# A change to a kernel

A Trainium2 kernel in raw Bass. Each change is traced through the code before it is run; then its result is given, and at the end why.

## The kernel

This version passes the check below.

~~~python
from contextlib import ExitStack
import concourse.bass as bass
from concourse import mybir
P = 128
F32 = mybir.dt.float32
U32 = mybir.dt.uint32
ALU = mybir.AluOpType
ACT = mybir.ActivationFunctionType
N_FEAT = 32
DEPTH = 256
HALVES = DEPTH // P
N_DENSE = 16
QUADS = P // 4
GROUP = 8
GROUPS = QUADS // GROUP
PAIRS = N_FEAT // 2
SLOTS = 8
K_TILES = 5
LATE = 24 * 16
CORNERS = LATE + 8 * 16
CORNER = 8 * 8
def pair_rows():
    def row(m, i):
        return i * (2 * N_FEAT - i - 1) // 2 + (m - i - 1) if i < m else -1
    rows = [row(m, i) for m in range(8, 32) for i in range(16)]
    rows += [row(m, i) for m in range(24, 32) for i in range(16, 32)]
    for corner in (0, 16):
        rows += [row(corner + m, corner + i) for m in range(8) for i in range(8)]
    n_pairs = N_FEAT * (N_FEAT - 1) // 2
    for c in range(N_DENSE):
        rows[CORNERS + CORNER * (c // 8) + c % 8] = n_pairs + c
    assert sorted(r for r in rows if r >= 0) == list(range(n_pairs + N_DENSE))
    return rows
def build(nc, ids, dense, tables, w1, b1, w2, b2, w3, y):
    batch = dense.shape[0]
    TILES = batch // P
    H1, H2 = w1.shape[2], w2.shape[1]
    M1, M2 = H1 // P, H2 // P
    with ExitStack() as ctx:
        def sb(name, shape, dt=F32):
            return ctx.enter_context(nc.sbuf_tensor(name, shape, dt))
        def ps(name, shape):
            return ctx.enter_context(nc.psum_tensor(name, shape, F32))
        def sem(name):
            return ctx.enter_context(nc.semaphore(name))
        ids_sb = [sb(f"ids_sb{k}", [P, N_FEAT], U32) for k in range(2)]
        X = sb("X", [P, N_FEAT, DEPTH])
        XT = [sb(f"XT{k}", [P, HALVES, P, N_FEAT]) for k in range(2)]
        Z = sb("Z", [P, N_FEAT, QUADS])
        T = sb("T", [P, N_FEAT, N_FEAT])
        C = sb("C", [P, K_TILES * P])
        TT = sb("TT", [P, K_TILES, P])
        h1 = sb("h1", [P, M1, P])
        h2 = sb("h2", [P, M2, P])
        y_sb = sb("y_sb", [1, batch])
        dense_sb = sb("dense_sb", [P, TILES, N_DENSE])
        w1_sb = sb("w1_sb", [P, K_TILES, H1])
        w2_sb = sb("w2_sb", [P, M1, H2])
        w3_sb = sb("w3_sb", [P, M2])
        b1_sb = sb("b1_sb", [P, M1])
        b2_sb = sb("b2_sb", [P, M2])
        ident = sb("ident", [P, P])
        xt_ps = [ps(f"xt_ps{k}", [P, 2, HALVES, P]) for k in range(2)]
        dots_ps = [ps(f"dots_ps{k}", [P, GROUP, P]) for k in range(2)]
        bank_a = ps("bank_a", [P, 4, P])
        bank_b = ps("bank_b", [P, 4, P])
        banks = [bank_a, bank_b]
        ids_landed = [sem(f"ids_landed{k}") for k in range(2)]
        gathered = [sem(f"gathered{f}") for f in range(N_FEAT)]
        dense_landed = sem("dense_landed")
        w1_landed = sem("w1_landed")
        w2_landed = sem("w2_landed")
        small_landed = sem("small_landed")
        ident_zeroed = sem("ident_zeroed")
        ident_ready = sem("ident_ready")
        ids_waited = sem("ids_waited")
        slots_waited = sem("slots_waited")
        turned = sem("turned")
        xt_by_dve = sem("xt_by_dve")
        xt_by_act = sem("xt_by_act")
        dots_done = sem("dots_done")
        z_by_dve = sem("z_by_dve")
        z_by_act = sem("z_by_act")
        z_turned = sem("z_turned")
        c_by_act = sem("c_by_act")
        c_turned = sem("c_turned")
        tt_by_dve = sem("tt_by_dve")
        tt_by_act = sem("tt_by_act")
        h1_summed = sem("h1_summed")
        h1_ready = sem("h1_ready")
        h2_summed = sem("h2_summed")
        h2_ready = sem("h2_ready")
        y_summed = sem("y_summed")
        y_ready = sem("y_ready")
        y_stored = sem("y_stored")
        y_q = y_sb[:, :].rearrange("o (t q j) -> o t j q", q=QUADS, j=4)
        ids_tiles = ids.bitcast(U32).rearrange("(t p) f -> t p f", p=P)
        block = ctx.enter_context(nc.Block())
        @block.sync
        def _(sp):
            def load_ids(t, k):
                sp.dma_start(ids_sb[k][:, :], ids_tiles[t]).then_inc(ids_landed[k], 16)
            load_ids(0, 0)
            load_ids(1, 1)
            dense_q = dense.rearrange("(t q j) c -> j q t c", j=4, q=QUADS)
            for j in range(4):
                sp.dma_start(dense_sb[32 * j:32 * j + 32, :, :], dense_q[j]).then_inc(dense_landed, 16)
            sp.dma_start(w1_sb[:, :, :], w1.rearrange("k p n -> p k n")).then_inc(w1_landed, 16)
            sp.dma_start(w2_sb[:, :, :], w2.rearrange("(k p) n -> p k n", p=P)).then_inc(w2_landed, 16)
            sp.dma_start(b1_sb[:, :], b1).then_inc(small_landed, 16)
            sp.dma_start(b2_sb[:, :], b2).then_inc(small_landed, 16)
            sp.dma_start(w3_sb[:, :], w3).then_inc(small_landed, 16)
            with sp.Fori(1, TILES // 2) as i:
                for k in range(2):
                    sp.wait_ge(turned, PAIRS * (2 * i + k - 1))
                    sp.dma_start(ids_sb[k][:, :], ids_tiles[2 * i + k]).then_inc(ids_landed[k], 16)
            sp.wait_ge(y_ready, TILES)
            sp.dma_start(y.rearrange("b o -> o b"), y_sb[:, :]).then_inc(y_stored, 16)
            sp.wait_ge(y_stored, 16)
        @block.gpsimd
        def _(pool):
            def gather_tile(t, k, first=False):
                pool.wait_ge(ids_landed[k], 8 * (t - k) + 16)
                pool.sem_inc(ids_waited, 1)
                for f in range(N_FEAT):
                    if not first and f % SLOTS == 0:
                        pool.wait_ge(turned, PAIRS * (t - 1) + (f + SLOTS) // 2)
                        pool.sem_inc(slots_waited, 1)
                    pool.indirect_dma_start(
                        X[:, f, :], None, tables[f], bass.IndirectOffsetOnAxis(ids_sb[k][:, f:f + 1], 0)
                    ).then_inc(gathered[f], 16)
            gather_tile(0, 0, first=True)
            pool.memset(ident[:, :], 0.0).then_inc(ident_zeroed, 1)
            pool.wait_ge(ident_zeroed, 1)
            pool.affine_select(out=ident[:, :], in_=ident[:, :], compare_op=ALU.not_equal, fill=1.0,
                               base=0, pattern=[[-1, P]], channel_multiplier=1).then_inc(ident_ready, 1)
            with pool.Fori(1, TILES // 2) as i:
                gather_tile(2 * i - 1, 1)
                gather_tile(2 * i, 0)
            gather_tile(TILES - 1, 1)
        @block.tensor
        def _(pe):
            def turn_pair(t, pair, first=False):
                if not (first and pair < 2):
                    pe.wait_ge((xt_by_dve, xt_by_act)[pair % 2], PAIRS // 2 * t + pair // 2)
                for e in range(2):
                    f = 2 * pair + e
                    pe.wait_ge(gathered[f], 16 * (t + 1))
                    for h in range(HALVES):
                        last = pe.transpose(xt_ps[pair % 2][:, e, h, :], X[:, f, h * P:(h + 1) * P], ident[:, :])
                last.then_inc(turned, 1)
            def dots_of(u, k, quad, first=False):
                if quad == 0:
                    pe.wait_ge(xt_by_dve, PAIRS // 2 * (u + 1))
                    pe.wait_ge(xt_by_act, PAIRS // 2 * (u + 1))
                g = quad // GROUP
                if quad % GROUP == 0 and not (first and g < 2):
                    pe.wait_ge(z_by_dve, GROUPS * u + g - 1)
                    pe.wait_ge(z_by_act, GROUPS * u + g - 1)
                for h in range(HALVES):
                    rows = XT[k][:, h, 4 * quad:4 * quad + 4, :].rearrange("p j f -> p (j f)")
                    last = pe.matmul(dots_ps[g % 2][:, quad % GROUP, :], rows, rows,
                                     start=(h == 0), stop=(h == HALVES - 1))
                if quad % GROUP == GROUP - 1:
                    last.then_inc(dots_done, 1)
            def layers(u, first=False):
                pe.wait_ge(c_by_act, u + 1)
                if not first:
                    pe.wait_ge(y_ready, u)
                for n in range(K_TILES):
                    out = bank_a[:, n, :] if n < 4 else bank_b[:, 0, :]
                    last = pe.transpose(out, C[:, n * P:(n + 1) * P], ident[:, :])
                last.then_inc(c_turned, 1)
                if first:
                    pe.wait_ge(w1_landed, 16)
                pe.wait_ge(tt_by_dve, u + 1)
                pe.wait_ge(tt_by_act, u + 1)
                for m in range(M1):
                    if m >= 2:
                        pe.wait_ge(h1_ready, M1 * u + m - 1)
                    for k in range(K_TILES):
                        last = pe.matmul(banks[m % 2][:, m, :], w1_sb[:, k, m * P:(m + 1) * P], TT[:, k, :],
                                         start=(k == 0), stop=(k == K_TILES - 1))
                    last.then_inc(h1_summed, 1)
                if first:
                    pe.wait_ge(w2_landed, 16)
                pe.wait_ge(h1_ready, M1 * (u + 1))
                for m in range(M2):
                    for k in range(M1):
                        last = pe.matmul(banks[m % 2][:, m, :], w2_sb[:, k, m * P:(m + 1) * P], h1[:, k, :],
                                         start=(k == 0), stop=(k == M1 - 1))
                    last.then_inc(h2_summed, 1)
                if first:
                    pe.wait_ge(small_landed, 48)
                pe.wait_ge(h2_ready, M2 * (u + 1))
                for k in range(M2):
                    last = pe.matmul(bank_a[0:1, 3, :], w3_sb[:, k:k + 1], h2[:, k, :],
                                     start=(k == 0), stop=(k == M2 - 1))
                last.then_inc(y_summed, 1)
            def tile_step(t, k, first=False):
                for pair in range(PAIRS):
                    turn_pair(t, pair)
                    dots_of(t - 1, k, 2 * pair, first)
                    dots_of(t - 1, k, 2 * pair + 1, first)
                layers(t - 1, first)
            pe.wait_ge(ident_ready, 1)
            for pair in range(PAIRS):
                turn_pair(0, pair, first=True)
            tile_step(1, 0, first=True)
            with pe.Fori(1, TILES // 2) as i:
                tile_step(2 * i, 1)
                tile_step(2 * i + 1, 0)
            for quad in range(QUADS):
                dots_of(TILES - 1, 1, quad)
            layers(TILES - 1)
        def copy_dots(engine_copy, g, j):
            lanes = slice(32 * j, 32 * j + 32)
            src = dots_ps[g % 2][lanes, :, 32 * j:32 * j + 32]
            dst = Z[lanes, :, g * GROUP:(g + 1) * GROUP].rearrange("p m q -> p q m")
            return engine_copy(dst, src)
        def copy_turned(engine_copy, k, pair):
            dst = XT[k][:, :, :, 2 * pair:2 * pair + 2].rearrange("p h b e -> p e h b")
            return engine_copy(dst, xt_ps[pair % 2][:, :, :, :])
        @block.vector
        def _(dve):
            def copy(dst, src):
                return dve.tensor_copy(dst, src)
            def even_pair(t, k, pair, early=False):
                dve.wait_ge(turned, PAIRS * t + pair + 1)
                if pair == 0 and not early:
                    dve.wait_ge(dots_done, GROUPS * (t - 1))
                copy_turned(copy, k, pair).then_inc(xt_by_dve, 1)
            def dots_group(u, g):
                dve.wait_ge(dots_done, GROUPS * u + g + 1)
                copy_dots(copy, g, 0)
                copy_dots(copy, g, 1).then_inc(z_by_dve, 1)
            def operand(u, first=False):
                dve.wait_ge(z_by_dve, GROUPS * (u + 1))
                dve.wait_ge(z_by_act, GROUPS * (u + 1))
                if not first:
                    dve.wait_ge(c_by_act, u)
                dve.transpose(T[:, :, :], Z[:, :, :]).then_inc(z_turned, 1)
                dve.wait_ge(c_turned, u + 1)
                dve.tensor_copy(TT[:, 0:4, :], bank_a[:, :, :]).then_inc(tt_by_dve, 1)
            def tile_step(t, k, early=False):
                for pair in range(0, PAIRS, 2):
                    even_pair(t, k, pair, early)
                    if pair % 4 == 2:
                        dots_group(t - 1, pair // 4)
                operand(t - 1, early)
            for pair in range(0, PAIRS, 2):
                even_pair(0, 0, pair, early=True)
            tile_step(1, 1, early=True)
            with dve.Fori(1, TILES // 2) as i:
                tile_step(2 * i, 0)
                tile_step(2 * i + 1, 1)
            for g in range(GROUPS):
                dots_group(TILES - 1, g)
            operand(TILES - 1)
        @block.scalar
        def _(act):
            def copy(dst, src):
                return act.activation(dst, src, ACT.Copy)
            def odd_pair(t, k, pair, early=False):
                act.wait_ge(turned, PAIRS * t + pair + 1)
                if pair == 1 and not early:
                    act.wait_ge(dots_done, GROUPS * (t - 1))
                copy_turned(copy, k, pair).then_inc(xt_by_act, 1)
            def dots_group(u, g, first=False):
                act.wait_ge(dots_done, GROUPS * u + g + 1)
                if g == 0 and not first:
                    act.wait_ge(z_turned, u)
                copy_dots(copy, g, 2)
                copy_dots(copy, g, 3).then_inc(z_by_act, 1)
            def layers(u, first=False):
                corners = C[:, CORNERS:].rearrange("p (a m i) -> p a m i", a=2, i=8)
                if first:
                    act.wait_ge(dense_landed, 64)
                else:
                    act.wait_ge(c_turned, u)
                copy(corners[:, :, 0, :], dense_sb[:, u, :].rearrange("p (a c) -> p a c", a=2))
                act.wait_ge(z_turned, u + 1)
                copy(C[:, 0:LATE].rearrange("p (m i) -> p m i", i=16), T[:, 8:32, 0:16])
                copy(C[:, LATE:CORNERS].rearrange("p (m i) -> p m i", i=16), T[:, 24:32, 16:32])
                copy(corners[:, 0, 1:8, :], T[:, 1:8, 0:8])
                copy(corners[:, 1, 1:8, :], T[:, 17:24, 16:24]).then_inc(c_by_act, 1)
                act.wait_ge(c_turned, u + 1)
                copy(TT[:, 4, :], bank_b[:, 0, :]).then_inc(tt_by_act, 1)
                if first:
                    act.wait_ge(small_landed, 48)
                for m in range(M1):
                    act.wait_ge(h1_summed, M1 * u + m + 1)
                    act.activation(h1[:, m, :], banks[m % 2][:, m, :], ACT.Relu, bias=b1_sb[:, m:m + 1]).then_inc(h1_ready, 1)
                for m in range(M2):
                    act.wait_ge(h2_summed, M2 * u + m + 1)
                    act.activation(h2[:, m, :], banks[m % 2][:, m, :], ACT.Relu, bias=b2_sb[:, m:m + 1]).then_inc(h2_ready, 1)
                act.wait_ge(y_summed, u + 1)
                copy(y_q[:, u, :, :], bank_a[0:1, 3, :].rearrange("o (j q) -> o j q", j=4)).then_inc(y_ready, 1)
            def tile_step(t, k, first=False):
                for pair in range(1, PAIRS, 2):
                    odd_pair(t, k, pair, first)
                    if pair % 4 == 3:
                        dots_group(t - 1, pair // 4, first)
                layers(t - 1, first)
            for pair in range(1, PAIRS, 2):
                odd_pair(0, 0, pair, early=True)
            tile_step(1, 1, first=True)
            with act.Fori(1, TILES // 2) as i:
                tile_step(2 * i, 0)
                tile_step(2 * i + 1, 1)
            for g in range(GROUPS):
                dots_group(TILES - 1, g)
            layers(TILES - 1)
def kernel(**inputs):
    import numpy as np
    import concourse.bacc as bacc
    from concourse.bass_utils import run_bass_kernel_spmd
    nc = bacc.Bacc("TRN2", target_bir_lowering=False, num_devices=1)
    arrays = {}
    def given(name, a):
        a = np.ascontiguousarray(a)
        arrays[name] = a
        return nc.dram_tensor(name, a.shape, mybir.dt.from_np(a.dtype), kind="ExternalInput").ap()
    w_top1 = np.asarray(inputs["W_top1"])
    w1 = np.zeros((K_TILES * P, w_top1.shape[1]), w_top1.dtype)
    rows = np.array(pair_rows())
    w1[rows >= 0] = w_top1[rows[rows >= 0]]
    ids = given("ids", inputs["ids"])
    dense = given("dense_ctx", inputs["dense_ctx"])
    tables = [given(f"tbl_{f}", inputs[f"tbl_{f}"]) for f in range(N_FEAT)]
    w1 = given("w1", w1.reshape(K_TILES, P, -1))
    b1 = given("b1", np.asarray(inputs["b_top1"]).reshape(-1, P).T)
    w2 = given("w2", inputs["W_top2"])
    b2 = given("b2", np.asarray(inputs["b_top2"]).reshape(-1, P).T)
    w3 = given("w3", np.asarray(inputs["W_top3"]).reshape(-1, P).T)
    y = nc.dram_tensor("y", (dense.shape[0], 1), F32, kind="ExternalOutput").ap()
    build(nc, ids, dense, tables, w1, b1, w2, b2, w3, y)
    result = run_bass_kernel_spmd(nc, [arrays], core_ids=[0])
    return result.results[0]["y"]
~~~

## The check

Each version is built for the chip and then run in the instruction-level simulator with its race detector on. The run must end, and the outputs must be finite and agree with the reference within bounds. A version can fail by a data race, a semaphore race, a deadlock, NaN or inf, wrong values, a read of memory that it has not written, or a refusal by the build. The simulator fills memory that was never written with NaN and refuses most reads of bytes that still belong to an earlier tile.

## Change 1, to the kernel above

~~~diff
--- before.py
+++ after.py
@@ -84,6 +84,7 @@
         z_turned = sem("z_turned")
         c_by_act = sem("c_by_act")
         c_turned = sem("c_turned")
+        banks_free = sem("banks_free")
         tt_by_dve = sem("tt_by_dve")
         tt_by_act = sem("tt_by_act")
         h1_summed = sem("h1_summed")
@@ -91,7 +92,6 @@
         h2_summed = sem("h2_summed")
         h2_ready = sem("h2_ready")
         y_summed = sem("y_summed")
-        y_ready = sem("y_ready")
         y_stored = sem("y_stored")
         y_q = y_sb[:, :].rearrange("o (t q j) -> o t j q", q=QUADS, j=4)
         ids_tiles = ids.bitcast(U32).rearrange("(t p) f -> t p f", p=P)
@@ -114,7 +114,7 @@
                 for k in range(2):
                     sp.wait_ge(turned, PAIRS * (2 * i + k - 1))
                     sp.dma_start(ids_sb[k][:, :], ids_tiles[2 * i + k]).then_inc(ids_landed[k], 16)
-            sp.wait_ge(y_ready, TILES)
+            sp.wait_ge(banks_free, TILES + 1)
             sp.dma_start(y.rearrange("b o -> o b"), y_sb[:, :]).then_inc(y_stored, 16)
             sp.wait_ge(y_stored, 16)
         @block.gpsimd
@@ -129,11 +129,11 @@
                     pool.indirect_dma_start(
                         X[:, f, :], None, tables[f], bass.IndirectOffsetOnAxis(ids_sb[k][:, f:f + 1], 0)
                     ).then_inc(gathered[f], 16)
-            gather_tile(0, 0, first=True)
             pool.memset(ident[:, :], 0.0).then_inc(ident_zeroed, 1)
             pool.wait_ge(ident_zeroed, 1)
             pool.affine_select(out=ident[:, :], in_=ident[:, :], compare_op=ALU.not_equal, fill=1.0,
                                base=0, pattern=[[-1, P]], channel_multiplier=1).then_inc(ident_ready, 1)
+            gather_tile(0, 0, first=True)
             with pool.Fori(1, TILES // 2) as i:
                 gather_tile(2 * i - 1, 1)
                 gather_tile(2 * i, 0)
@@ -163,56 +163,72 @@
                                      start=(h == 0), stop=(h == HALVES - 1))
                 if quad % GROUP == GROUP - 1:
                     last.then_inc(dots_done, 1)
-            def layers(u, first=False):
-                pe.wait_ge(c_by_act, u + 1)
-                if not first:
-                    pe.wait_ge(y_ready, u)
+            def turn_c(u):
+                pe.wait_ge(c_by_act, u + 2)
+                pe.wait_ge(banks_free, u + 1)
                 for n in range(K_TILES):
                     out = bank_a[:, n, :] if n < 4 else bank_b[:, 0, :]
                     last = pe.transpose(out, C[:, n * P:(n + 1) * P], ident[:, :])
                 last.then_inc(c_turned, 1)
-                if first:
-                    pe.wait_ge(w1_landed, 16)
-                pe.wait_ge(tt_by_dve, u + 1)
-                pe.wait_ge(tt_by_act, u + 1)
-                for m in range(M1):
+            def layer1(u, chunks):
+                for m in chunks:
+                    if m == 0:
+                        pe.wait_ge(tt_by_dve, u + 1)
+                        pe.wait_ge(tt_by_act, u + 1)
                     if m >= 2:
                         pe.wait_ge(h1_ready, M1 * u + m - 1)
                     for k in range(K_TILES):
                         last = pe.matmul(banks[m % 2][:, m, :], w1_sb[:, k, m * P:(m + 1) * P], TT[:, k, :],
                                          start=(k == 0), stop=(k == K_TILES - 1))
                     last.then_inc(h1_summed, 1)
-                if first:
-                    pe.wait_ge(w2_landed, 16)
+            def layer2(u):
                 pe.wait_ge(h1_ready, M1 * (u + 1))
                 for m in range(M2):
                     for k in range(M1):
                         last = pe.matmul(banks[m % 2][:, m, :], w2_sb[:, k, m * P:(m + 1) * P], h1[:, k, :],
                                          start=(k == 0), stop=(k == M1 - 1))
                     last.then_inc(h2_summed, 1)
-                if first:
-                    pe.wait_ge(small_landed, 48)
+            def layer3(u):
                 pe.wait_ge(h2_ready, M2 * (u + 1))
                 for k in range(M2):
                     last = pe.matmul(bank_a[0:1, 3, :], w3_sb[:, k:k + 1], h2[:, k, :],
                                      start=(k == 0), stop=(k == M2 - 1))
                 last.then_inc(y_summed, 1)
-            def tile_step(t, k, first=False):
+            def layers_after(pair, u):
+                if pair == 4:
+                    turn_c(u)
+                if pair in (6, 7, 8, 9):
+                    layer1(u, [pair - 6])
+                if pair == 12:
+                    layer2(u)
+                if pair == 14:
+                    layer3(u)
+            def tile_step(t, k, layered=True):
                 for pair in range(PAIRS):
                     turn_pair(t, pair)
-                    dots_of(t - 1, k, 2 * pair, first)
-                    dots_of(t - 1, k, 2 * pair + 1, first)
-                layers(t - 1, first)
+                    dots_of(t - 1, k, 2 * pair, not layered)
+                    dots_of(t - 1, k, 2 * pair + 1, not layered)
+                    if layered:
+                        layers_after(pair, t - 2)
+            pe.sem_inc(c_turned, 1)
             pe.wait_ge(ident_ready, 1)
             for pair in range(PAIRS):
                 turn_pair(0, pair, first=True)
-            tile_step(1, 0, first=True)
+            tile_step(1, 0, layered=False)
+            pe.wait_ge(w1_landed, 16)
+            pe.wait_ge(w2_landed, 16)
+            pe.wait_ge(small_landed, 48)
             with pe.Fori(1, TILES // 2) as i:
                 tile_step(2 * i, 1)
                 tile_step(2 * i + 1, 0)
-            for quad in range(QUADS):
-                dots_of(TILES - 1, 1, quad)
-            layers(TILES - 1)
+            for pair in range(PAIRS):
+                dots_of(TILES - 1, 1, 2 * pair)
+                dots_of(TILES - 1, 1, 2 * pair + 1)
+                layers_after(pair, TILES - 2)
+            turn_c(TILES - 1)
+            layer1(TILES - 1, range(M1))
+            layer2(TILES - 1)
+            layer3(TILES - 1)
         def copy_dots(engine_copy, g, j):
             lanes = slice(32 * j, 32 * j + 32)
             src = dots_ps[g % 2][lanes, :, 32 * j:32 * j + 32]
@@ -234,28 +250,35 @@
                 dve.wait_ge(dots_done, GROUPS * u + g + 1)
                 copy_dots(copy, g, 0)
                 copy_dots(copy, g, 1).then_inc(z_by_dve, 1)
-            def operand(u, first=False):
+            def turn_z(u):
                 dve.wait_ge(z_by_dve, GROUPS * (u + 1))
                 dve.wait_ge(z_by_act, GROUPS * (u + 1))
-                if not first:
-                    dve.wait_ge(c_by_act, u)
+                dve.wait_ge(c_by_act, u + 1)
                 dve.transpose(T[:, :, :], Z[:, :, :]).then_inc(z_turned, 1)
-                dve.wait_ge(c_turned, u + 1)
+            def operand(u):
+                dve.wait_ge(c_turned, u + 2)
                 dve.tensor_copy(TT[:, 0:4, :], bank_a[:, :, :]).then_inc(tt_by_dve, 1)
-            def tile_step(t, k, early=False):
+            def tile_step(t, k, layered=True):
                 for pair in range(0, PAIRS, 2):
-                    even_pair(t, k, pair, early)
+                    even_pair(t, k, pair, not layered)
+                    if layered and pair == 0:
+                        turn_z(t - 2)
+                    if layered and pair == 4:
+                        operand(t - 2)
                     if pair % 4 == 2:
                         dots_group(t - 1, pair // 4)
-                operand(t - 1, early)
             for pair in range(0, PAIRS, 2):
                 even_pair(0, 0, pair, early=True)
-            tile_step(1, 1, early=True)
+            tile_step(1, 1, layered=False)
             with dve.Fori(1, TILES // 2) as i:
                 tile_step(2 * i, 0)
                 tile_step(2 * i + 1, 1)
-            for g in range(GROUPS):
+            turn_z(TILES - 2)
+            dots_group(TILES - 1, 0)
+            operand(TILES - 2)
+            for g in range(1, GROUPS):
                 dots_group(TILES - 1, g)
+            turn_z(TILES - 1)
             operand(TILES - 1)
         @block.scalar
         def _(act):
@@ -272,45 +295,70 @@
                     act.wait_ge(z_turned, u)
                 copy_dots(copy, g, 2)
                 copy_dots(copy, g, 3).then_inc(z_by_act, 1)
-            def layers(u, first=False):
+            def pick(u):
                 corners = C[:, CORNERS:].rearrange("p (a m i) -> p a m i", a=2, i=8)
-                if first:
-                    act.wait_ge(dense_landed, 64)
-                else:
-                    act.wait_ge(c_turned, u)
+                act.wait_ge(c_turned, u + 1)
                 copy(corners[:, :, 0, :], dense_sb[:, u, :].rearrange("p (a c) -> p a c", a=2))
                 act.wait_ge(z_turned, u + 1)
                 copy(C[:, 0:LATE].rearrange("p (m i) -> p m i", i=16), T[:, 8:32, 0:16])
                 copy(C[:, LATE:CORNERS].rearrange("p (m i) -> p m i", i=16), T[:, 24:32, 16:32])
                 copy(corners[:, 0, 1:8, :], T[:, 1:8, 0:8])
                 copy(corners[:, 1, 1:8, :], T[:, 17:24, 16:24]).then_inc(c_by_act, 1)
-                act.wait_ge(c_turned, u + 1)
+            def operand(u):
+                act.wait_ge(c_turned, u + 2)
                 copy(TT[:, 4, :], bank_b[:, 0, :]).then_inc(tt_by_act, 1)
-                if first:
-                    act.wait_ge(small_landed, 48)
-                for m in range(M1):
+            def relu1(u, chunks):
+                for m in chunks:
                     act.wait_ge(h1_summed, M1 * u + m + 1)
                     act.activation(h1[:, m, :], banks[m % 2][:, m, :], ACT.Relu, bias=b1_sb[:, m:m + 1]).then_inc(h1_ready, 1)
+            def relu2(u):
                 for m in range(M2):
                     act.wait_ge(h2_summed, M2 * u + m + 1)
                     act.activation(h2[:, m, :], banks[m % 2][:, m, :], ACT.Relu, bias=b2_sb[:, m:m + 1]).then_inc(h2_ready, 1)
+            def out(u):
                 act.wait_ge(y_summed, u + 1)
-                copy(y_q[:, u, :, :], bank_a[0:1, 3, :].rearrange("o (j q) -> o j q", j=4)).then_inc(y_ready, 1)
-            def tile_step(t, k, first=False):
+                copy(y_q[:, u, :, :], bank_a[0:1, 3, :].rearrange("o (j q) -> o j q", j=4)).then_inc(banks_free, 1)
+            def layers_after(pair, u):
+                if pair == 1:
+                    pick(u)
+                if pair == 5:
+                    operand(u)
+                if pair == 7:
+                    relu1(u, [0])
+                if pair == 9:
+                    relu1(u, [1, 2])
+                if pair == 11:
+                    relu1(u, [3])
+                if pair == 13:
+                    relu2(u)
+                if pair == 15:
+                    out(u)
+            def tile_step(t, k, layered=True):
                 for pair in range(1, PAIRS, 2):
-                    odd_pair(t, k, pair, first)
+                    odd_pair(t, k, pair, not layered)
+                    if layered:
+                        layers_after(pair, t - 2)
                     if pair % 4 == 3:
-                        dots_group(t - 1, pair // 4, first)
-                layers(t - 1, first)
+                        dots_group(t - 1, pair // 4, not layered)
+            act.sem_inc(banks_free, 1)
+            act.sem_inc(c_by_act, 1)
             for pair in range(1, PAIRS, 2):
                 odd_pair(0, 0, pair, early=True)
-            tile_step(1, 1, first=True)
+            tile_step(1, 1, layered=False)
+            act.wait_ge(dense_landed, 64)
+            act.wait_ge(small_landed, 48)
             with act.Fori(1, TILES // 2) as i:
                 tile_step(2 * i, 0)
                 tile_step(2 * i + 1, 1)
-            for g in range(GROUPS):
-                dots_group(TILES - 1, g)
-            layers(TILES - 1)
+            for pair in range(1, PAIRS, 2):
+                layers_after(pair, TILES - 2)
+                if pair % 4 == 3:
+                    dots_group(TILES - 1, pair // 4)
+            pick(TILES - 1)
+            operand(TILES - 1)
+            relu1(TILES - 1, range(M1))
+            relu2(TILES - 1)
+            out(TILES - 1)
 def kernel(**inputs):
     import numpy as np
     import concourse.bacc as bacc
~~~

### Trace

1. Hunks in order.
- Semaphores: `banks_free` added, `y_ready` removed.
- SP: the final store waits on `banks_free >= TILES + 1`.
- Pool: the `ident` build moves ahead of `gather_tile(0, 0)`.
- PE: `layers` splits into `turn_c`, `layer1`, `layer2`, `layer3`, run for u = t-2 after pairs 4, 6-9, 12, 14. New `pe.sem_inc(c_turned, 1)`; weight waits hoisted; new tail. Touches `bank_a`, `bank_b`, C, TT, h1, h2.
- DVE: `turn_z(t-2)` after pair 0, `operand(t-2)` after pair 4; new tail. Touches Z, T, TT.
- ACT: `pick`, `operand`, `relu1`, `relu2`, `out` after odd pairs; seeds for `banks_free` and `c_by_act`; hoisted waits; new tail.

2. Counts with seeds. After tile u, `c_turned`, `c_by_act` and `banks_free` each hold u+2. `turn_c(u)` waits `c_by_act >= u+2` (pick(u)) and `banks_free >= u+1` (out(u-1); the seed for u = 0). Both `operand(u)` wait `c_turned >= u+2`, which is turn_c(u). `pick(u)` waits `c_turned >= u+1`, which is turn_c(u-1). `turn_z(u)` waits `c_by_act >= u+1`, which is pick(u-1). SP's TILES+1 is reached by out(TILES-1). Every threshold names the right producer.

3. Can a seed be confused with a later increment? The seed is a sequencer instruction. The first engine increment of `c_turned` follows `c_by_act >= 2`, hence pick(0), which waited for the seed. pick(0)'s increment follows `z_turned >= 1`, and turn_z(0) waited for the `c_by_act` seed. out(0) follows turn_c(0), which waited for the `banks_free` seed. Each seed is observed before the next increment can fire.

4. Chunk counts. The lists [0], [1,2], [3] and pairs 6-9 fix M1 = 4. H1 is not printed; `banks[m % 2][:, m, :]` on a 4-slot bank allows at most M1 = 4. The reading continues with M1 = 4.

5. Z, write after read. DVE order in step t: even_pair 0, turn_z(t-2), even_pair 2, dots_group(t-1, 0), which writes Z lanes 0-63, columns 0-7. turn_z(t-2) reads all of Z. ACT's writes wait `z_turned >= u` with u = t-1, which is turn_z(t-2), so lanes 64-127 are covered. DVE's own `dots_group` has only `dve.wait_ge(dots_done, GROUPS * u + g + 1)`. Is the DVE write ordered after the DVE transpose completes?

6. The old route. `operand(u)` followed the transpose with `dve.wait_ge(c_turned, u + 1)`, a chain z_turned → ACT c_by_act → PE c_turned. That made the transpose complete before the next Z write. In the new code this wait comes after pair 4, later than dots_group(t-1, 0).

7. A new route through `dots_done`? For t = 2, dots_group(1, 0) waits `dots_done >= 5`, raised by quad 7, after PE pair 3. PE pair 2 waits `xt_by_dve >= 8t + 1 = 17`. Tiles 0 and 1 give 16, so 17 is even_pair 0 of tile 2, issued before turn_z(0). PE pair 3 waits `xt_by_act >= 17`, which is odd_pair 1, issued before pick(0). The wait in even_pair 2, `turned >= 35`, is PE pair 2, the same chain. At quad 0, `z_by_dve >= 3` concerns tile 0's copies. No semaphore chain carries `z_turned` to this write.

8. What the queue gives. The Trainium skill, "PSUM — Partial Sum Buffer", states that the VectorE queue is strict FIFO. The Trainium skill, "VectorE: DVE Perf Modes", states that the next op does not start until the pipe has emptied, and that this is no visibility fence for a read after a write. The pair here is a write after a read, with the `copy_turned` of pair 2 between them, so the transpose has consumed its input before the Z write starts. In the tail, `turn_z(TILES - 2)` directly precedes `dots_group(TILES - 1, 0)`; the drain rule alone covers that pair. The read-after-write side is fenced by `dve.wait_ge(z_by_dve, GROUPS * (u + 1))`. The order rests on the engine, not on a semaphore, which leaves this as the weakest place.

9. T and C. turn_z(u) overwrites T after pick(u-1) has read it, and pick(u) reads T after `z_turned >= u+1`. C is rewritten after turn_c(u-1). `dense_landed >= 64` precedes the loop that holds pick(0). The `first` flag skips the `z_turned` wait only for u = 0, g = 0, the first write of Z.

10. Banks. turn_c(u) writes both banks after out(u-1), which follows relu2(u-1) through layer3. layer1 m = 0 waits for both TT copies before writing `bank_a`; m = 1 follows in PE order on `bank_b`. m = 2 waits `h1_ready >= 4u+1` (relu 0, `bank_a`) and m = 3 waits 4u+2 (relu 1, `bank_b`). layer2 waits 4(u+1); layer3 waits for all relu2. TT is rewritten after turn_c(u), which follows out(u-1). h1 and h2 writes follow sums of the current tile. No two engines share `bank_a` or `bank_b` unordered.

11. Deadlock in a middle step, PE by PE need.
- Pair 2's quads are free; ACT pick needs turn_z, which needs tile t-2's Z copies from the previous step.
- Pair 4 needs even_pair 2. turn_c needs pick (ACT pair 1). DVE operand comes after even_pair 4, whose `turned` precedes turn_c.
- Pair 5 needs odd_pair 3. Pair 6 needs even_pair 4; layer1 m = 0 needs the operands at DVE pair 4 and ACT pair 5, both reachable.
- Pair 8 needs even_pair 6. Quad 16 (g = 2) needs group 0 copied, done at DVE pair 2 and ACT pair 3. m = 2 needs relu 0 at ACT pair 7.
- Pair 9 needs odd_pair 7; m = 3 needs relu 1, placed after odd_pair 9, whose `turned` is already raised; sum 1 exists.
- Pair 11 needs odd_pair 9. Quad 24 needs group 1, at DVE pair 6 and ACT pair 7; `dots_done` for it came at pair 7. layer2 needs relu 3 at ACT pair 11, after turn 11.
- Pair 13 needs odd_pair 11; layer3 needs relu2 at ACT pair 13. out at pair 15 needs layer3.
No cycle appears.

12. Tail. Quad 0 needs `xt_by_*` at 8·TILES, met in the last step. turn_c(TILES-2) needs pick, ACT's first tail action. DVE runs turn_z, group 0 (PE pair 3), operand (PE pair 4). ACT runs pick, group 0, operand, relu 0, group 1 (PE pair 7), relu 1 and 2, relu 3, group 2, relu2, out, group 3. PE's m = 2, m = 3 and quad 24 find their producers earlier in those lists. The last tile is serial. The layers cover u = 0 to TILES-1 once each.

13. Pool and weights. `ident_zeroed` still separates memset and affine_select; the gather waits are unchanged. The `w1`, `w2` and `small_landed >= 48` waits precede the first layer on PE and the first bias read on ACT. No allocation grows.

14. Weighing. Counts, banks and progress close on quoted waits. The riskiest new access is DVE's Z write in dots_group(t-1, 0) after `dve.transpose(T, Z)`, closed by the VectorE's in-order, drained execution rather than by a semaphore. A detector demanding a semaphore there would report a data race, the second-ranked outcome. The forecast is a pass.

Verdict before the run: it passes the check (chance of passing: 57 in 100).

### Result

The version failed with a data race.

~~~text
RaceCondition: Single-core race (core 0)
WRITE(Z) without proper synchronization with prior op READ(Z) which is DVE instruction #26, but this WRITE is only synchronized with DVE instructions through #25.
Prior Instruction I-1622 : DVE StreamTranspose wait:S[c_by_act]>=R[DVE_tmp_1613] out=[dt.float32@T_set:[[1024, 128], [1, 1024]]] in=[dt.float32@Z_set:[[1024, 128], [1, 1024]]]  update:S[z_turned]++1
Current Instruction I-1630 : DVE TensorCopy wait:S[dots_done]>=R[DVE_tmp_1627] out=[dt.float32@Z_set:[[1024, 32], [1, 8], [32, 32]]] in=[dt.float32@dots_ps0_set:[[1024, 32], [128, 8], [1, 32]]] 
~~~

## Trying a fix

Steps 5 to 7 found it; step 8 wrongly dismissed it. StreamTranspose I-1622, instruction #26, reads Z; TensorCopy I-1630 writes Z, synchronized through #25 only. `turn_z` must wait for its own `z_turned` increment, which also covers the tail's `dots_group(TILES - 1, 0)`.

~~~diff
--- before.py
+++ after.py
@@ -256,4 +256,5 @@
                 dve.wait_ge(c_by_act, u + 1)
                 dve.transpose(T[:, :, :], Z[:, :, :]).then_inc(z_turned, 1)
+                dve.wait_ge(z_turned, u + 1)
             def operand(u):
                 dve.wait_ge(c_turned, u + 2)
~~~

The transpose of tile u raises `z_turned` to u + 1, so the new wait orders every later VectorE write of Z after that read, in the loop and in the tail. It needs nothing but an instruction already issued, so it adds no cycle. The next increment follows the wait in program order, so the count stays exact. The remaining risk is a second race hidden by the first; T, C, TT and the banks were recounted and close on semaphores. Chance of passing: 90 in 100.

The patched version passed the check.

The pass confirms that a wait on the transpose's own completion closes the race in the loop and the tail, though the patched version was not run on a chip. It cures the fault and keeps the overlapped layers. It holds DVE slightly earlier than needed: pair 2's copy, which leaves Z alone, now waits too. A wait at `g == 0` in DVE's `dots_group`, as ACT has, is another place by the same rule; so `turn_z` need not be where the wait stands, as the try's "must" has it.

## Why change 1 failed

The rule comes from the message: DVE queue order alone does not synchronize this write, so it needs a semaphore chain from the read or from a later DVE compute instruction, or an explicit drain in between. In the passing kernel `dve.wait_ge(c_turned, u + 1)` right after the transpose ended that chain.

Chip harm is unsettled. The Trainium skill, "VectorE: DVE Perf Modes", describes a drain but says an op that is not held starts earlier, and the same-engine stale results that it reports are reads after writes, whereas this is a write after a read.

The trace in hindsight. Step 8 overrode step 7 with "so the transpose has consumed its input before the Z write starts". It assumed that the drain between VectorE ops counts as an order for the detector. Its sentence on the tail, "the drain rule alone covers that pair", rests on the same assumption. It also left out the warning on the page it cites, that a next op that is not held starts earlier.

The printed code pointed the other way. The passing kernel puts semaphores between instructions of one engine, as in `dve.wait_ge(z_by_dve, GROUPS * (u + 1))` before the transpose. ACT's `dots_group` has `act.wait_ge(z_turned, u)`, with no counterpart on DVE. Step 14 repeated the mistake with "closed by the VectorE's in-order, drained execution rather than by a semaphore", and should have ranked the race first.

The trace named no second fault, and the patched version showed none.

To carry over. When a change moves stages within one engine's program, list each buffer that the engine reads and later rewrites, and find the semaphore chain that leads to the write from the completion of the reader or of a later compute instruction of that engine, or an explicit drain in between. If the moved wait was the only chain, expect the race detector to object although both instructions share the VectorE queue.
